# A change to a kernel

A Trainium2 kernel in raw Bass. Each change is traced through the code before it is run; then its result is given, and at the end why.

## The inputs

From the reference program:

~~~python
kernel_name = 'mk_vit_tower_cls_d1_tok_img1024_r4_d35e48'
~~~

The reference program's inputs, by name, type and shape:

~~~text
x: float32 [4, 512, 256, 4]
cls_tok: float32 [1, 1, 256]
L0_tok_W0: float32 [512, 256]
L0_tok_W1: float32 [512, 256]
L0_tok_Wo: float32 [256, 512]
L0_attn_Wq1: float32 [256, 256]
L0_attn_Wq2: float32 [256, 256]
L0_attn_Wk1: float32 [256, 256]
L0_attn_Wk2: float32 [256, 256]
L0_attn_Wv: float32 [256, 512]
L0_attn_Wc: float32 [512, 256]
L0_attn_lq1: float32 [16, 16]
L0_attn_lk1: float32 [16, 16]
L0_attn_lq2: float32 [16, 16]
L0_attn_lk2: float32 [16, 16]
L0_ffn_router_w: float32 [64, 256]
L0_ffn_correction_bias: float32 [64]
L0_ffn_up_w: float32 [64, 256, 128]
L0_ffn_down_w: float32 [64, 128, 256]
L0_ffn_shared_up_w: float32 [256, 512]
L0_ffn_shared_down_w: float32 [512, 256]
~~~

## The kernel

This version passes the check below. Parts that the changes do not touch are left out, as marked.

~~~python
from contextlib import ExitStack
import math
import concourse.bass as bass
from concourse import mybir
ALU = mybir.AluOpType
ACT = mybir.ActivationFunctionType
F32 = mybir.dt.float32
BF16 = mybir.dt.bfloat16
F32R = mybir.dt.float32r
AX_X = mybir.AxisListType.X
LN_EPS = 1e-05
LAMBDA_INIT = 0.8 - 0.6 * math.exp(-0.3 * (2 - 1))
ROUTE_SCALE = 2.5
MASKED = -1.0e30
def wait(eng, sem, value):
    if not (isinstance(value, int) and value <= 0):
        eng.wait_ge(sem, value)
def vit_layer(nc, x, cls_tok, W0, W1, Wo, Wq1, Wq2, Wk1, Wk2, Wv, Wc, lq1, lk1, lq2, lk2,
              router_w, correction_bias, up_w, down_w, shared_up_w, shared_down_w, out):
    B, S, D, E = x.shape
    P = 128
    T = S + 1
# ... lines 23 to 25 left out
    H = lq1.shape[0]
    HS = lq1.shape[1]
    VD = 2 * HS
    HG = P // (2 * HS)
    NG = H // HG
    XT = S // P
    NQ = S // P
    NR = NQ + 1
    rn = [P] * NQ + [T - S]
    N = B * T
# ... lines 36 to 38 left out
    I = up_w.shape[2]
# ... lines 40 to 51 left out
    with ExitStack() as ctx:
        def sb(name, shape, dt=F32):
            return ctx.enter_context(nc.sbuf_tensor(name, shape, dt))
        def sem(name):
            return ctx.enter_context(nc.semaphore(name))
        ps = ctx.enter_context(nc.psum_tensor("ps", [P, 8, 512], F32))
        TC = 3 * HS
        ident = sb("ident", [P, P])
        identb = sb("identb", [P, P], BF16)
        causal = sb("causal", [P, P], BF16)
# ... lines 62 to 71 left out
        unused = sb("unused", [P, 1])
        lam_in = sb("lam_in", [P, 4, H, HS])
        lam_s = sb("lam_s", [P, 2, H])
        neg_lam = sb("neg_lam", [P, H])
        lam_diag = sb("lam_diag", [H, H])
        neg_lam_col = sb("neg_lam_col", [H, 1])
        w0t = sb("w0t", [P, DC, DE])
        w1t = sb("w1t", [P, DC, DE])
        wot = sb("wot", [P, EC, D])
        wq = sb("wq", [P, DC, NG * P])
        wk = sb("wk", [P, DC, NG * P])
        wv = sb("wv", [P, DC, H * VD])
        wc = sb("wc", [P, H * VD // P, D])
        xraw = sb("xraw", [P, XT, D * E])
        xt_tok = sb("xt_tok", [P, DC, S])
        gate = sb("gate", [P, 2, S // 2])
        hid_tok = sb("hid_tok", [P, EC, T])
        h = sb("h", [P, NR, D])
        st6 = sb("st6", [P, NR, 6])
        mv = sb("mv", [P, NR, 2])
        rs = sb("rs", [P, NR])
        xh = sb("xh", [P, 2, D])
# ... lines 94 to 100 stand in the diff
        pr = sb("pr", [P, 2, 2, po[NQ]])
        negm = sb("negm", [P, 2, NQ, 2])
        lsum = sb("lsum", [P, 2, 2, NQ])
        rc = sb("rc", [P, 2, 2, NQ])
        coef = sb("coef", [P, 2, NQ])
        att_t = sb("att_t", [P, po[NQ]])
        yraw = sb("yraw", [P, HG * NQ, VD])
        ytail = sb("ytail", [1, H, VD])
        y = sb("y", [P, HG * NQ, VD])
        ysum = sb("ysum", [P, 2, HG * NQ])
        ysq = sb("ysq", [P, HG * NQ, VD])
        yrs = sb("yrs", [P, HG * NQ])
        yn = sb("yn", [P, NR, H * VD])
        yt = sb("yt", [P, H * VD // P, P])
        o = sb("o", [P, NR, D])
        pt = sb("pt", [TC, T])
        pt2 = sb("pt2", [H, T])
        negt = sb("negt", [TC, 1])
        lt = sb("lt", [TC, 1])
        lt2 = sb("lt2", [H, 1])
        rt = sb("rt", [H, 2])
        ct = sb("ct", [H, 1])
        att_tail = sb("att_tail", [P, NR * H])
        tm = sb("tm", [H, H * VD])
        names = """consts_in wtok_in wattn_in x_in pool_const dve_const setup lam_exp wt_ps wt_even wt_odd
            x_ps x_sb gu_ps gate_sb hid_sb to_ps h_sb st_sb mv_sb veps_sb rs_sb xh_sb xht_ps xht_sb
            qk_ps hi_sb lo_sb qkt_ps qkt_hi qkt_lo qblk_sb v_ps v_sb rp_ps rpq_sb rpk_sb
            ts_ps tmax_sb texp_sb tcopy_sb tstep tatt_sb tt_ps tt_sb tv_ps tm_sb ty_ps ty_sb
            s_ps max_sb exp_sb coef_sb att_sb att_ps attt_even attt_odd pv_ps y_sb
            nstep yc_sb ysq_sb yvar_sb yrs_sb yrs_scaled yn_sb yt_ps yt_sb pc_ps pc_sb h_out o_out""".split()
        sems = {n: sem(n) for n in names}
        (consts_in, wtok_in, wattn_in, x_in, pool_const, dve_const, setup, lam_exp, wt_ps, wt_even, wt_odd,
         x_ps, x_sb, gu_ps, gate_sb, hid_sb, to_ps, h_sb, st_sb, mv_sb, veps_sb, rs_sb, xh_sb, xht_ps, xht_sb,
         qk_ps, hi_sb, lo_sb, qkt_ps, qkt_hi, qkt_lo, qblk_sb, v_ps, v_sb, rp_ps, rpq_sb, rpk_sb,
         ts_ps, tmax_sb, texp_sb, tcopy_sb, tstep, tatt_sb, tt_ps, tt_sb, tv_ps, tm_sb, ty_ps, ty_sb,
         s_ps, max_sb, exp_sb, coef_sb, att_sb, att_ps, attt_even, attt_odd, pv_ps, y_sb,
# ... lines 137 to 140 left out
        BG = 7
        SLOTS = H * NQ
# ... lines 143 to 145 left out
        last_slot = SLOTS - 1 + L_PV
        V_ORDER = (0, NQ, 1, 2, 3)
        NORM_Y = 3
        flat = pr[:, :, :, :].rearrange("p a b n -> p (a b n)")
# ... lines 150 to 153 left out
        for raw, dst in ((w0_raw, w0t), (w1_raw, w1t)):
# ... lines 155 to 163 left out
        def schedule(first, last):
# ... lines 165 to 169 left out
            for sl in range(SLOTS):
# ... lines 171 to 179 left out
            for i in V_ORDER:
                place("v", i, 0)
            for i in range(NR):
                place("yt", i, -1, 2 * NORM_Y)
                place("pc", i, -1)
            for kind in ("tt", "tv", "ty"):
                place(kind, 0, 0)
            for kind, i in token_pieces():
                if kind == "xh" and i == 0:
                    place(kind, i, 1, free[0] + 2 * NQ)
                else:
                    place(kind, i, 1)
            for j in range(2 * NG):
                place("qk", j, 1, 2 * (NQ * (HG * (j // 2 + 1) - 1) - 1))
            if not last:
                at[2 * SLOTS].append(("rp", 0, 1))
                at[2 * SLOTS + 2].append(("rp", 1, 1))
            return at
        prologue = ([(k, i, 0) for k, i in token_pieces()] + [("qk", j, 0) for j in range(2 * NG)]
                    + [("rp", 0, 0), ("rp", 1, 0)])
        plan = schedule(False, False)
        slot_of = {piece: k // 2 for k, at_k in enumerate(plan) for piece in at_k}
# ... lines 202 to 207 stand in the diff
                    "v": (v_sb, t * NR + (i + 1)), "tt": (tt_sb, t + 1), "tv": (tm_sb, t + 1), "ty": (ty_sb, t + 1),
                    "rp": ((rpq_sb, rpk_sb)[i % 2], t * H + (i // 2 + 1)),
                    "yt": (yt_sb, t * NR + (i + 1)), "pc": (pc_sb, t * NR + (i + 1))}[kind]
        block = ctx.enter_context(nc.Block())
        def load_x(sp, b):
            sp.dma_start(xraw[:, :, :], x[b].rearrange("(t p) d e -> p t (d e)", p=P)).then_inc(x_in, 16)
        @block.sync
        def _(sp):
            load_x(sp, 0)
            sp.dma_start(w0_raw, W0.rearrange("(c p) d -> p c d", p=P)).then_inc(wtok_in, 16)
            sp.dma_start(w1_raw, W1.rearrange("(c p) d -> p c d", p=P)).then_inc(wtok_in, 16)
            sp.dma_start(wo_raw, Wo.rearrange("(c p) d -> p c d", p=P)).then_inc(wtok_in, 16)
            for k, w in enumerate((lq1, lk1, lq2, lk2)):
                sp.dma_start(lam_in[:, k, :, :], w.partition_broadcast(P)).then_inc(consts_in, 16)
            sp.dma_start(cls_row[0:1, :], cls_tok.rearrange("a b d -> (a b) d")).then_inc(consts_in, 16)
            for w, dst in (((Wq1, Wq2), wq), ((Wk1, Wk2), wk)):
                for m in range(2):
                    for c in range(DC):
                        sp.dma_start(dst[:, c, :].rearrange("p (j m k) -> p j m k", m=2, k=HS)[:, :, m, :],
                                     w[m][c * P:(c + 1) * P, :].rearrange("p (j k) -> p j k", k=HS)
                                     ).then_inc(wattn_in, 16)
            sp.dma_start(wv[:, :, :], Wv.rearrange("(c p) d -> p c d", p=P)).then_inc(wattn_in, 16)
            sp.dma_start(wc[:, :, :], Wc.rearrange("(c p) d -> p c d", p=P)).then_inc(wattn_in, 16)
            def store(b, ready, src, dst, done):
                for i in range(NR):
                    sp.wait_ge(ready, b * NR + (i + 1))
                    sp.dma_start(dst[bass.ds(b * T + P * i, rn[i]), :], src[0:rn[i], i, :]).then_inc(done, 16)
# ... lines 235 to 240 left out
            with sp.Fori(1, B - 2) as b:
# ... lines 242 to 245 left out
            store(B - 3, pc_sb, o, o_dram, o_out)
            store(B - 1, h_sb, h, h_dram, h_out)
            store(B - 2, pc_sb, o, o_dram, o_out)
            store(B - 1, pc_sb, o, o_dram, o_out)
            sp.wait_ge(h_out, 16 * NR * B)
            sp.wait_ge(o_out, 16 * NR * B)
        @block.gpsimd
        def _(pool):
            nc.gpsimd.memset(ident[:, :], 0.0).then_inc(pool_const, 1)
            nc.gpsimd.memset(causal[:, :], 0.0).then_inc(pool_const, 1)
# ... lines 256 to 263 left out
            nc.gpsimd.affine_select(out=causal[:, :], in_=causal[:, :], compare_op=ALU.is_ge, fill=MASKED,
# ... lines 265 to 271 left out
            nc.gpsimd.tensor_copy(identb[:, :], ident[:, :]).then_inc(pool_const, 1)
# ... lines 273 to 277 left out
                nc.gpsimd.tensor_tensor(rs[:, :], rs[:, :], neg_half[:, 0:NR], ALU.pow).then_inc(rs_sb, 1)
            def head_scale(b, k):
                m = 1 if k == 0 else P
                pool.wait_ge(yc_sb, b * NN + (k + 1))
                nc.gpsimd.tensor_tensor(ysq[0:m, :, :], y[0:m, :, :], y[0:m, :, :], ALU.mult).then_inc(ysq_sb, 1)
                pool.wait_ge(yvar_sb, b * NN + (k + 1))
                nc.gpsimd.tensor_tensor(yrs[0:m, :], ysum[0:m, 1, :], neg_half[0:m, :], ALU.pow).then_inc(yrs_sb, 1)
            def batch(b, first, last):
                if not first:
                    head_scale(b - 1, NG)
                todo = [(centre_slot[k], k) for k in range(NG)]
                if not last:
                    todo.append((slot_of[("to", NR - 1, 1)], None))
                for _, k in sorted(todo, key=lambda e: e[0]):
                    if k is None:
                        norm_scale(b + 1)
                    else:
                        head_scale(b, k)
            norm_scale(0)
            batch(0, True, False)
            with pool.Fori(1, B - 1) as b:
                batch(b, False, False)
            batch(B - 1, False, True)
# ... lines 301 to 307 stand in the diff
                    act.wait_ge(wt_ps, n + 1)
                    nc.scalar.copy(dst, ps[:, n % 8, 0:P]).then_inc(wt_even, 1)
            def piece(kind, i, t, bank):
                src = ps[:, bank, :]
                if kind == "x":
                    act.wait_ge(x_ps, t * DC + (i + 1))
                    wait(act, gu_ps, t * GU)
                    nc.scalar.copy(xt_tok[:, i, :], src).then_inc(x_sb, 1)
                elif kind == "gu":
                    act.wait_ge(gu_ps, t * GU + (i + 1))
                    wait(act, hid_sb, t * GU + max(i - 1, 0))
                    nc.scalar.activation(gate[:, i % 2, :], src[:, 0:S // 2], ACT.Relu).then_inc(gate_sb, 1)
                elif kind == "xh":
                    act.wait_ge(xht_ps, t * NR + (i + 1))
                    wait(act, v_ps, t * NR)
                    nc.scalar.copy(xt[:, :, P * i:P * i + rn[i]],
                                   src[:, 0:DC * rn[i]].rearrange("p (c n) -> p c n", c=DC)).then_inc(xht_sb, 1)
                elif kind == "qk":
                    g = i // 2
                    act.wait_ge(qk_ps, t * (2 * NG) + (i + 1))
                    wait(act, rp_ps, t * (2 * H) - 2 * H + 2 * HG * (g + 1))
                    dst = (qs, ks)[i % 2]
                    nc.scalar.activation(dst[:, 0, g, 0:S], src, ACT.Copy, scale=(HS ** -0.5, 1.0)[i % 2]
                                         ).then_inc(hi_sb, 1)
                elif kind == "qkt":
                    act.wait_ge(qkt_ps, t + 1)
                    wait(act, ts_ps, t)
                    nc.scalar.activation(qs[:, 0, :, S:T].rearrange("p g n -> p (g n)"), src[:, 0:NG], ACT.Copy,
                                         scale=HS ** -0.5)
                    nc.scalar.activation(ks[:, 0, :, S:T].rearrange("p g n -> p (g n)"), src[:, NG:2 * NG], ACT.Copy
                                         ).then_inc(qkt_hi, 1)
                elif kind == "v":
                    m = rn[i]
                    act.wait_ge(v_ps, t * NR + (V_ORDER.index(i) + 1))
                    wait(act, pv_ps, t * SLOTS)
                    wait(act, tv_ps, t)
                    nc.scalar.copy(v[0:m, i, :], src[0:m, :]).then_inc(v_sb, 1)
                elif kind == "rp" and i % 2 == 0:
# ... lines 346 to 352 stand in the diff
                                   src[:, 0:H * VD // P * rn[i]].rearrange("p (c n) -> p c n", n=rn[i])
                                   ).then_inc(yt_sb, 1)
                elif kind == "pc":
                    act.wait_ge(pc_ps, t * NR + (i + 1))
                    nc.scalar.copy(o[0:rn[i], i, :], src[0:rn[i], 0:D]).then_inc(pc_sb, 1)
            def tail_exp(b):
                act.wait_ge(tmax_sb, b + 1)
                wait(act, tatt_sb, b)
                nc.scalar.activation(pt[:, :], ps[0:TC, 0:2, :].rearrange("p k n -> p (k n)")[:, 0:T], ACT.Exp,
                                     bias=negt[:, 0:1], accum_out=lt[:, 0:1]).then_inc(texp_sb, 1)
                act.wait_ge(texp_sb, b + 1)
                wait(act, tt_ps, b)
                nc.scalar.copy(pt2[:, :], pt[2 * HS:3 * HS, :])
                nc.scalar.copy(lt2[:, :], lt[2 * HS:3 * HS, :]).then_inc(tcopy_sb, 1)
            def batch(b, first, last):
                at = schedule(first, last)
                for s in range(last_slot + 1):
                    c = s - L_TURN - 1
                    if c >= 0 and c < SLOTS and c % 2 == 1:
                        i = c % NQ
                        act.wait_ge(att_ps, b * SLOTS + (c + 1))
# ... lines 374 to 380 stand in the diff
                        n, i = divmod(s, NQ)
                        nk = P * (i + 1)
# ... lines 383 to 396 stand in the diff
            batch(0, True, False)
            with act.Fori(1, B - 1) as b:
                batch(b, False, False)
            batch(B - 1, False, True)
            for k in range(2 * NR):
                piece(("yt", "pc")[k % 2], k // 2, B - 1, BG)
        @block.vector
        def _(dve):
            nc.vector.memset(mv[:, :, :], 1.0).then_inc(dve_const, 1)
# ... lines 406 to 411 stand in the diff
            dve.wait_ge(consts_in, 5 * 16)
            nc.vector.tensor_tensor(lam_in[:, 0:2, :, :], lam_in[:, 0:4:2, :, :], lam_in[:, 1:4:2, :, :], ALU.mult
                                    ).then_inc(setup, 1)
            dve.wait_ge(setup, 4)
            nc.vector.tensor_reduce(lam_s[:, :, :], lam_in[:, 0:2, :, :], AX_X, ALU.add).then_inc(dve_const, 1)
            dve.wait_ge(pool_const, 13)
            nc.vector.tensor_reduce(which[:, :, :], ident[:, :].rearrange("p (j m d) -> p j m d", m=2, d=HS), AX_X,
                                    ALU.add).then_inc(setup, 1)
            for qk, places in enumerate((((0, 1), (2, 3)), ((0, 2), (1, 3)))):
                for part in range(2):
                    for j in range(HG):
                        for c in places[part]:
                            cp = nc.vector.tensor_copy(
                                sel[:, qk, part, j, :].rearrange("p (m c d) -> p m c d", m=2, d=HS)[:, :, c, :],
                                ident[:, 2 * HS * j:2 * HS * (j + 1)].rearrange("p (m d) -> p m d", m=2))
            cp.then_inc(setup, 1)
            dve.wait_ge(setup, 6)
            for g in range(NG):
                for m in range(2):
                    cp = nc.vector.tensor_copy(blk[:, g, 2 * HS * m + HG * g:2 * HS * m + HG * (g + 1)],
                                               which[:, :, m])
            cp.then_inc(setup, 1)
# ... lines 434 to 440 left out
            nc.vector.tensor_reduce(neg_lam_col[:, :], lam_diag[:, :], AX_X, ALU.add).then_inc(setup, 1)
            for n, (_, dst) in enumerate(wt_jobs):
                if n % 2 == 1:
                    dve.wait_ge(wt_ps, n + 1)
                    nc.vector.tensor_copy(dst, ps[:, n % 8, 0:P]).then_inc(wt_odd, 1)
            dve.wait_ge(setup, 11)
            def piece(kind, i, t, bank):
                src = ps[:, bank, :]
                if kind == "gu":
# ... lines 450 to 452 left out
                    nc.vector.tensor_tensor(hid_tok[:, c, 1 + S // 2 * half:1 + S // 2 * (half + 1)], gate[:, i % 2, :],
                                            src[:, S // 2:S], ALU.mult).then_inc(hid_sb, 1)
                elif kind == "to":
# ... lines 456 to 458 left out
                    nc.vector.tensor_copy(h[0:m, i, :], src[0:m, 0:D]).then_inc(h_sb, 1)
# ... lines 460 to 466 left out
                elif kind == "qk":
# ... lines 468 to 470 left out
                    nc.vector.scalar_tensor_tensor(out=dst[:, 1, g, 0:S], in0=src, scalar=(HS ** -0.5, 1.0)[i % 2],
                                                   in1=dst[:, 0, g, 0:S].bitcast(F32), op0=ALU.mult,
                                                   op1=ALU.subtract).then_inc(lo_sb, 1)
                elif kind == "qkt":
                    dve.wait_ge(qkt_hi, t + 1)
                    for dst, a, sc in ((qs, 0, HS ** -0.5), (ks, NG, 1.0)):
                        lo = nc.vector.scalar_tensor_tensor(
                            out=dst[:, 1, :, S:T].rearrange("p g n -> p (g n)"), in0=src[:, a:a + NG], scalar=sc,
                            in1=dst[:, 0, :, S:T].bitcast(F32).rearrange("p g n -> p (g n)"), op0=ALU.mult,
# ... lines 480 to 482 left out
                    for part in range(2):
                        for g in range(NG):
                            q = nc.vector.tensor_scalar(qblk[:, part, TC * g:TC * (g + 1)], blk[:, g, :],
                                                        qs[:, part, g, S:T].bitcast(F32), None, ALU.mult)
                    q.then_inc(qblk_sb, 1)
                elif kind == "rp" and i % 2 == 1:
                    n = i // 2
                    dve.wait_ge(rp_ps, t * (2 * H) + (i + 1))
                    wait(dve, s_ps, t * SLOTS + NQ * (n - 1))
                    nc.vector.tensor_copy(k4[:, n % 2, :], src).then_inc(rpk_sb, 1)
                elif kind == "tt":
                    dve.wait_ge(tt_ps, t + 1)
                    nc.vector.tensor_copy(att_tail[:, 0:NQ * H], src[:, 0:NQ * H])
                    nc.vector.tensor_copy(att_tail[0:1, NQ * H:NR * H], src[0:1, NQ * H:NR * H]).then_inc(tt_sb, 1)
                elif kind == "tv":
                    dve.wait_ge(tv_ps, t + 1)
                    nc.vector.tensor_tensor(tm[:, :], own_head[:, :], src[0:H, :], ALU.mult).then_inc(tm_sb, 1)
                elif kind == "ty":
                    dve.wait_ge(ty_ps, t + 1)
                    nc.vector.tensor_copy(ytail[:, :, :].rearrange("p h d -> p (h d)"), src[0:1, :]
# ... lines 503 to 509 left out
            def tail_max(b):
                dve.wait_ge(ts_ps, b + 1)
                nc.vector.tensor_reduce(negt[:, :], ps[0:TC, 0:2, :].rearrange("p k n -> p (k n)")[:, 0:T], AX_X,
                                        ALU.max, negate=True).then_inc(tmax_sb, 1)
# ... lines 514 to 524 left out
            def coefs(b, n):
                dve.wait_ge(exp_sb, b * SLOTS + NQ * (n + 1))
# ... lines 527 to 532 left out
            def take_y(b, n):
                dve.wait_ge(pv_ps, b * SLOTS + NQ * (n + 1))
                nc.vector.tensor_tensor(yraw[:, NQ * (n % HG):NQ * (n % HG + 1), :],
                                        ps[:, YB, 0:NQ * VD].rearrange("p (i d) -> p i d", d=VD),
                                        rc[:, n % 2, 0, :].unsqueeze(2).to_broadcast([P, NQ, VD]), ALU.mult
                                        ).then_inc(y_sb, 1)
            def centre(b, k):
# ... lines 540 to 545 left out
                src = yraw if k else ytail
                nc.vector.tensor_reduce(ysum[0:m, 0, :], src[0:m, :, :], AX_X, ALU.add).then_inc(nstep, 1)
# ... lines 548 to 550 left out
                nc.vector.tensor_tensor(y[0:m, :, :], src[0:m, :, :],
                                        ysum[0:m, 0, :].unsqueeze(2).to_broadcast([m, HG * NQ, VD]), ALU.subtract
                                        ).then_inc(yc_sb, 1)
            def spread(b, k):
# ... lines 555 to 557 left out
                nc.vector.tensor_reduce(ysum[0:m, 1, :], ysq[0:m, :, :], AX_X, ALU.add).then_inc(nstep, 1)
# ... lines 559 to 566 left out
                dve.wait_ge(yrs_scaled, b * NN + (k + 1))
                if k == 0:
                    wait(dve, yt_ps, b * NR)
                    nc.vector.tensor_tensor(yn[0:1, NQ, :].rearrange("p (h d) -> p h d", d=VD), y[0:1, :, :],
                                            yrs[0:1, :].unsqueeze(2).to_broadcast([1, HG * NQ, VD]), ALU.mult
                                            ).then_inc(yn_sb, 1)
                    return
                for j in range(HG):
                    hd = HG * (k - 1) + j
                    last = nc.vector.tensor_tensor(
                        yn[:, 0:NQ, VD * hd:VD * (hd + 1)], y[:, NQ * j:NQ * (j + 1), :],
                        yrs[:, NQ * j:NQ * (j + 1)].unsqueeze(2).to_broadcast([P, NQ, VD]), ALU.mult)
                last.then_inc(yn_sb, 1)
            def batch(b, first, last):
                at = schedule(first, last)
                for s in range(last_slot + 1):
                    c = s - L_TURN - 1
                    if c >= 0 and c < SLOTS and c % 2 == 0:
                        i = c % NQ
                        dve.wait_ge(att_ps, b * SLOTS + (c + 1))
                        wait(dve, pv_ps, b * SLOTS + max(c - NQ + 1, 0))
                        nc.vector.tensor_copy(att_t[:, po[i]:po[i + 1]], ps[:, TP, 0:P * (i + 1)]
                                              ).then_inc(attt_even, 1)
# ... lines 590 to 599 stand in the diff
                        if i == 0:
                            coefs(b, n)
                        cut = slice(po[i], po[i + 1])
                        nc.vector.scalar_tensor_tensor(out=pr[:, n % 2, 0, cut], in0=pr[:, n % 2, 1, cut],
                                                       scalar=coef[:, n % 2, i:i + 1], in1=pr[:, n % 2, 0, cut],
                                                       op0=ALU.mult, op1=ALU.add).then_inc(att_sb, 1)
                    if not last:
                        if s == SLOTS:
                            tail_max(b + 1)
# ... lines 609 to 615 stand in the diff
                        for i in range(NR):
                            if norm_rows[i] == s:
                                normalise(b + 1, i)
                    if not first:
                        if s == 0:
                            centre(b - 1, NG)
                        if s == 1:
                            spread(b - 1, NG)
                        if s == NORM_Y - 1:
                            scale_y(b - 1, NG)
                    for k in range(NG):
                        if s == centre_slot[k]:
                            centre(b, k)
                        if s == centre_slot[k] + 1:
                            spread(b, k)
                        if s == centre_slot[k] + 3:
                            scale_y(b, k)
            for k, (kind, i, t) in enumerate(prologue):
                if kind == "xh":
                    normalise(t, i)
                piece(kind, i, t, k % 4)
            tail_max(0)
            tail_combine(0)
            batch(0, True, False)
            with dve.Fori(1, B - 1) as b:
                batch(b, False, False)
            batch(B - 1, False, True)
            centre(B - 1, NG)
            spread(B - 1, NG)
            scale_y(B - 1, NG)
        @block.tensor
# ... lines 647 to 653 stand in the diff
                nc.tensor.transpose(ps[:, n % 8, 0:P], raw, ident[:, :]).then_inc(wt_ps, 1)
            pe.wait_ge(wt_even, len(wt_jobs) // 2)
            pe.wait_ge(wt_odd, len(wt_jobs) // 2)
            pe.wait_ge(consts_in, 5 * 16)
            pe.wait_ge(setup, 7)
            def take_waits(dst):
                nc.tensor.matmul(dst[0:32, 0:2], ident[:, 0:32], ident[:, 0:2], start=True, stop=True)
            def piece(kind, i, t, bank):
                dst = ps[:, bank, :]
                if kind == "x":
                    pe.wait_ge(x_in, t * 16 + 16)
                    for q in range(XT):
                        xv = xraw[:, q, :].rearrange("p (d e) -> p d e", e=E)[:, i * P:(i + 1) * P, 0]
                        last = nc.tensor.transpose(dst[:, q * P:(q + 1) * P], xv, ident[:, :])
                    last.then_inc(x_ps, 1)
                elif kind == "gu":
                    c, half = divmod(i, 2)
                    cols = slice(S // 2 * half, S // 2 * (half + 1))
                    pe.wait_ge(x_sb, t * DC + DC)
                    for k, w in enumerate((w0t, w1t)):
                        for d in range(DC):
                            last = nc.tensor.matmul(dst[:, S // 2 * k:S // 2 * (k + 1)], w[:, d, c * P:(c + 1) * P],
                                                    xt_tok[:, d, cols], start=(d == 0), stop=(d == DC - 1))
# ... lines 677 to 696 left out
                elif kind == "qk":
# ... lines 698 to 700 left out
                    for d in range(DC):
                        last = nc.tensor.matmul(dst, w[:, d, g * P:(g + 1) * P], xt[:, d, 0:S],
                                                start=(d == 0), stop=(d == DC - 1))
                    last.then_inc(qk_ps, 1)
                elif kind == "qkt":
                    pe.wait_ge(xht_sb, t * NR + NR)
                    for j in range(2 * NG):
                        w, g = ((wq, wk)[j // NG], j % NG)
                        for d in range(DC):
                            last = nc.tensor.matmul(dst[:, j:j + 1], w[:, d, g * P:(g + 1) * P], xt[:, d, S:T],
# ... lines 711 to 718 left out
                elif kind == "rp":
                    n, qk = divmod(i, 2)
                    g, j = divmod(n, HG)
                    src = (qs, ks)[qk]
                    pe.wait_ge(lo_sb, t * (2 * NG) + (2 * g + qk + 1))
                    for part in range(2):
                        last = nc.tensor.matmul(dst, sel[:, qk, part, j, :], src[:, part, g, 0:S],
# ... lines 726 to 745 left out
                elif kind == "yt":
                    m = rn[i]
                    pe.wait_ge(yn_sb, t * NN + NN)
                    if m < P:
                        take_waits(dst)
                    for c in range(H * VD // P):
                        last = nc.tensor.transpose(dst[:, c * m:(c + 1) * m], yn[0:m, i, c * P:(c + 1) * P],
                                                   ident[0:m, 0:m])
                    last.then_inc(yt_ps, 1)
                elif kind == "pc":
                    m = rn[i]
                    pe.wait_ge(yt_sb, t * NR + (i + 1))
                    for c in range(H * VD // P):
                        last = nc.tensor.matmul(dst[0:m, 0:D], yt[:, c, 0:m], wc[:, c, :],
                                                start=(c == 0), stop=(c == H * VD // P - 1))
                    last.then_inc(pc_ps, 1)
            def tail_scores(b):
                wait(pe, exp_sb, b * SLOTS)
                pe.wait_ge(qblk_sb, b + 1)
                pe.wait_ge(lo_sb, b * (2 * NG) + 2 * NG)
                for a, z, bank in ((0, S, 0), (S, T + 1, 1)):
                    for g in range(NG):
                        for k in range(4):
                            last = nc.tensor.matmul(ps[:, bank, 0:z - a], qblk[:, k // 2, TC * g:TC * g + P],
# ... lines 770 to 775 stand in the diff
                if s >= 2:
                    pe.wait_ge(exp_sb, b * SLOTS + (s - 1))
                else:
                    pe.wait_ge(texp_sb, b + 1)
# ... lines 780 to 793 stand in the diff
                pe.wait_ge(att_sb, b * SLOTS + (c + 1))
                wait(pe, attt_even if c % 2 == 0 else attt_odd, b * (SLOTS // 2) + c // 2)
                for j in range(i + 1):
                    last = nc.tensor.transpose(ps[:, TP + c % 2, P * j:P * (j + 1)],
                                               pr[:, n % 2, 0, po[i] + P * j:po[i] + P * (j + 1)], ident[:, :])
                last.then_inc(att_ps, 1)
            def values(b, c):
                n, i = divmod(c, NQ)
                pe.wait_ge(attt_even if c % 2 == 0 else attt_odd, b * (SLOTS // 2) + (c // 2 + 1))
                if c == 0:
                    pe.wait_ge(v_sb, b * NR + NR)
                if i == 0:
                    wait(pe, y_sb, b * H + n)
                for j in range(i + 1):
# ... lines 808 to 820 stand in the diff
                for s in range(last_slot + 1):
                    if s < SLOTS:
                        scores(b, s)
# ... lines 824 to 836 stand in the diff
                    s2, v2 = left(k2, i2, t2)
                    pe.wait_ge(s2, v2)
                if kind == "qkt" and k:
                    pe.wait_ge(wattn_in, (2 * 2 * DC + 2) * 16)
                piece(kind, i, t, k % 4)
            for k2, i2, t2 in prologue[-4:]:
                s2, v2 = left(k2, i2, t2)
                pe.wait_ge(s2, v2)
            tail_scores(0)
# ... lines 846 to 857 stand in the diff
        def sem(name):
            return ctx.enter_context(nc.semaphore(name))
        ps = ctx.enter_context(nc.psum_tensor("ps2", [P, 8, 512], F32))
        ident = sb("ident2", [P, P])
        half = sb("half", [P, NT])
        zeros = sb("zeros", [P, DC * I + D])
        lower = sb("lower", [P, G, G])
        bias = sb("bias", [P, NX])
        rw_raw = sb("rw_raw", [P, D])
        rw_t = sb("rw_t", [P, DC, NX])
        acc = sb("acc", [P, NT, D])
        oacc = sb("oacc", [P, NT, D])
        st6 = sb("st62", [P, NT, 6])
        mv = sb("mv2", [P, NT, 2])
        rs = sb("rs2", [P, NT])
        x2 = sb("x2", [P, 2, D])
        x2t = sb("x2t", [P, DC, N])
        score = sb("score", [P, NT, NX])
        sfc = sb("sfc", [P, NT, NX])
        eq = sb("eq", [P, NT, NX])
        rest = sb("rest", [P, NT, NX])
        g1 = sb("g1", [P, NT, G])
# ... lines 880 to 886 left out
        UPW = slice(0, DC * I)
        DNW = slice(DC * I, WC)
# ... lines 889 to 940 left out
        def _(sp):
# ... lines 942 to 944 left out
            for k, (a, z) in enumerate(chunks):
                for src, dst in ((h_dram, acc), (o_dram, oacc)):
                    sp.dma_start(dst[:, a:z, :], src[P * a:P * z, :].rearrange("(t p) d -> p t d", p=P)
                                 ).then_inc(h2_in[k], 16)
            if full < NT:
                for src, dst in ((h_dram, acc), (o_dram, oacc)):
                    sp.dma_start(dst[0:tn[full], full, :], src[P * full:N, :]).then_inc(h2_in[4], 16)
# ... lines 952 to 982 left out
        def _(pool):
# ... lines 984 to 1015 left out
            for t in range(NT):
                cols = slice(P * t, P * t + tn[t])
# ... lines 1018 to 1039 left out
        def _(act):
            act.wait_ge(rw_ps, 1)
            nc.scalar.copy(rw_t[:, :, :], ps[:, 7, 0:DC * NX].rearrange("p (c n) -> p c n", c=DC)).then_inc(rw_sb, 1)
            for t in range(NT):
                n = tn[t]
                act.wait_ge(x2_ps, t + 1)
                nc.scalar.copy(x2t[:, :, P * t:P * t + n],
                               ps[:, UP + t % 2, 0:DC * n].rearrange("p (c n) -> p c n", c=DC))
                nc.scalar.copy(x2h[:, :, P * t:P * t + n],
                               ps[:, UP + t % 2, 0:DC * n].rearrange("p (c n) -> p c n", c=DC)).then_inc(x2h_sb, 1)
            for t in range(NT):
                act.wait_ge(logit_ps, t + 1)
                act.wait_ge(clear_sb, 2)
                nc.scalar.activation(score[0:tn[t], t, :], ps[0:tn[t], LG + t % 2, 0:NX], ACT.Exp, scale=-1.0
                                     ).then_inc(sig_sb, 1)
            def expert(n, k):
# ... lines 1056 to 1059 left out
                def high(u):
                    act.wait_ge(sq_sb, n * NU + (u + 1))
                    nc.scalar.copy(hid_h[:, k, u0[u]:u0[u + 1]], hid[:, k, u0[u]:u0[u + 1]]).then_inc(hidh_sb, 1)
                for u in range(NU):
                    act.wait_ge(up_ps, n * NU + (u + 1))
                    wait(act, sq_sb, n * NU + max(u - 1, 0))
                    nc.scalar.activation(r[:, u % 2, 0:u0[u + 1] - u0[u]], ps[:, UP + u, 0:u0[u + 1] - u0[u]], ACT.Relu
# ... lines 1067 to 1088 left out
        def _(dve):
# ... lines 1090 to 1126 left out
            def group_scores():
# ... lines 1128 to 1134 left out
                link(nc.vector.tensor_reduce(g1[:, :, :], grp, AX_X, ALU.max))
                link(nc.vector.tensor_tensor(eqg, grp, over(g1[:, :, :], GE), ALU.is_equal))
                link(nc.vector.tensor_reduce(gc[:, :, :], eqg, AX_X, ALU.add))
# ... lines 1138 to 1141 left out
                link(nc.vector.tensor_reduce(g2[:, :, :], resg, AX_X, ALU.max))
# ... lines 1143 to 1146 left out
            def pick_groups():
# ... lines 1148 to 1153 left out
                link(nc.vector.tensor_reduce(gc[:, :, :], eqg, AX_X, ALU.add))
# ... lines 1155 to 1157 left out
            def pick_experts():
# ... lines 1159 to 1166 left out
                link(nc.vector.tensor_reduce(wsum[:, :], eq[:, :, :], AX_X, ALU.add))
# ... lines 1168 to 1173 left out
            def low(n, k):
                for u in range(NU):
                    cols = slice(u0[u], u0[u + 1])
# ... lines 1177 to 1179 left out
            def add(n, k):
                for q in range(NP):
                    dve.wait_ge(down_ps, n * NP + (q + 1))
                    for t in range(2 * q, min(2 * q + 2, NT)):
                        m = tn[t]
                        w = 1.0 if k is None else cur[0:m, k, t:t + 1]
                        last = nc.vector.scalar_tensor_tensor(
                            out=acc[0:m, t, :], in0=ps[0:m, DN + q % 3, D * (t % 2):D * (t % 2 + 1)], scalar=w,
# ... lines 1188 to 1218 left out
        def _(pe):
            pe.wait_ge(pool_c2, 5)
            pe.wait_ge(w_in, 2 * 16)
            for c in range(DC):
                last = nc.tensor.transpose(ps[:, 7, c * NX:(c + 1) * NX], rw_raw[0:NX, c * P:(c + 1) * P],
                                           ident[0:NX, 0:NX])
            last.then_inc(rw_ps, 1)
            for t in range(NT):
# ... lines 1227 to 1230 left out
                for c in range(DC):
                    last = nc.tensor.transpose(ps[:, UP + t % 2, c * n:(c + 1) * n], x2[0:n, t % 2, c * P:(c + 1) * P],
# ... lines 1233 to 1236 left out
            for t in range(NT):
# ... lines 1238 to 1240 left out
                for c in range(DC):
                    last = nc.tensor.matmul(ps[0:n, LG + t % 2, 0:NX], x2t[:, c, P * t:P * t + n], rw_t[:, c, :],
# ... lines 1243 to 1249 left out
            def up(n, slot):
                pe.wait_ge(upl_sb, n + 1)
                for u in range(NU):
                    cols = slice(u0[u], u0[u + 1])
# ... lines 1254 to 1258 left out
                    for c in range(DC):
                        w = slice(I * c, I * (c + 1))
                        pairs += [(wh[:, slot, w], x2h[:, c, cols]), (wh[:, slot, w], x2l[:, c, cols]),
                                  (wl[:, slot, w], x2h[:, c, cols])]
                    products(ps[:, UP + u, 0:u0[u + 1] - u0[u]], pairs).then_inc(up_ps, 1)
            def down(n, k, slot):
                w = DNW
                pe.wait_ge(downl_sb, n + 1)
                for q in range(NP):
# ... lines 1268 to 1272 left out
                    for t in range(2 * q, min(2 * q + 2, NT)):
                        rows = slice(P * t, P * (t + 1))
                        pe.wait_ge(hidl_sb, n * NU + (upto[t] + 1))
                        last = products(ps[:, DN + q % 3, D * (t % 2):D * (t % 2 + 1)],
                                        [(hid_h[:, k, rows], wh[:, slot, w]), (hid_h[:, k, rows], wl[:, slot, w]),
                                         (hid_l[:, k, rows], wh[:, slot, w])])
# ... lines 1279 to 1319 left out
~~~

## The check

Each version is built for the chip and then run in the instruction-level simulator with its race detector on. The run must end, and the outputs must be finite and agree with the reference within bounds. A version can fail by a data race, a semaphore race, a deadlock, NaN or inf, wrong values, a read of memory that it has not written, or a refusal by the build. The simulator fills memory that was never written with NaN and refuses most reads of bytes that still belong to an earlier tile.

## Change 1, to the kernel above

~~~diff
--- before.py
+++ after.py
@@ -94,7 +94,7 @@
         xt = sb("xt", [P, DC, T])
         qs = sb("qs", [P, 2, NG, T + 1], F32R)
         ks = sb("ks", [P, 2, NG, T + 1], F32R)
-        q4 = sb("q4", [P, 2, S], F32R)
+        q4 = sb("q4", [P, 2, 2, S], F32R)
         k4 = sb("k4", [P, 2, S], F32R)
         v = sb("v", [P, NR, H * VD])
         po = [P * i * (i + 1) // 2 for i in range(NQ + 1)]
@@ -202,6 +202,13 @@
         last_piece = [piece for at_k in plan for piece in at_k][-1]
         centre_slot = [slot_of[("ty", 0, 0)] + 1] + [NQ * HG * k + L_PV for k in range(1, NG)]
         norm_rows = [slot_of[("xh", i, 1)] - 1 for i in range(NR)]
+        def bank_of(k):
+            return {(0, 1): 1, (1, 1): 3}.get((k // 2 % NQ, k % 2), BG) if k < 2 * SLOTS else BG
+        def score_view(i):
+            nk, k = P * (i + 1), 2 * (i % 2)
+            if 2 * nk <= 512:
+                return ps[:, k, :].rearrange("p (m n) -> p m n", m=2)[:, :, 0:nk]
+            return ps[:, k:k + 2, 0:nk]
         def left(kind, i, t):
             return {"x": (x_sb, t * DC + (i + 1)), "gu": (hid_sb, t * GU + (i + 1)), "to": (h_sb, t * NR + (i + 1)),
                     "xh": (xht_sb, t * NR + (i + 1)), "qk": (lo_sb, t * (2 * NG) + (i + 1)), "qkt": (qkt_lo, t + 1),
@@ -301,7 +308,7 @@
             head_scale(B - 1, NG)
         @block.scalar
         def _(act):
-            act.wait_ge(dve_const, 5)
+            act.wait_ge(dve_const, 6)
             nc.scalar.activation(lam_s[:, :, :], lam_s[:, :, :], ACT.Exp).then_inc(lam_exp, 1)
             for n, (_, dst) in enumerate(wt_jobs):
                 if n % 2 == 0:
@@ -346,7 +353,10 @@
                     n = i // 2
                     act.wait_ge(rp_ps, t * (2 * H) + (i + 1))
                     wait(act, s_ps, t * SLOTS + NQ * (n - 1))
-                    nc.scalar.copy(q4[:, n % 2, :], src).then_inc(rpq_sb, 1)
+                    for m in range(2):
+                        rows = slice(4 * HS * m, 4 * HS * (m + 1))
+                        q = nc.scalar.copy(q4[rows, n % 2, m, :], src[rows, :])
+                    q.then_inc(rpq_sb, 1)
                 elif kind == "yt":
                     act.wait_ge(yt_ps, t * NR + (i + 1))
                     nc.scalar.copy(yt[:, :, 0:rn[i]],
@@ -374,7 +384,7 @@
                         wait(act, pv_ps, b * SLOTS + max(c - NQ + 1, 0))
                         nc.scalar.copy(att_t[:, po[i]:po[i + 1]], ps[:, TP + 1, 0:P * (i + 1)]).then_inc(attt_odd, 1)
                     for kind, i, dt in at[2 * s]:
-                        piece(kind, i, b + dt, BG)
+                        piece(kind, i, b + dt, bank_of(2 * s))
                     if s == SLOTS // 2 and not first:
                         act.wait_ge(o_out, b * (NR * 16))
                     if s < SLOTS:
@@ -383,14 +393,14 @@
                         act.wait_ge(max_sb, b * SLOTS + (s + 1))
                         wait(act, att_ps, b * SLOTS + (s - 2 * NQ + 1 if n >= 2 else 0))
                         for m in range(2):
-                            e = nc.scalar.activation(pr[:, n % 2, m, po[i]:po[i] + nk], ps[:, 2 * (s % 2) + m, 0:nk],
+                            e = nc.scalar.activation(pr[:, n % 2, m, po[i]:po[i] + nk], score_view(i)[:, m, :],
                                                      ACT.Exp, bias=negm[:, n % 2, i, m:m + 1],
                                                      accum_out=lsum[:, n % 2, m, i:i + 1])
                         e.then_inc(exp_sb, 1)
                     if s == SLOTS + 1 and not last:
                         tail_exp(b + 1)
                     for kind, i, dt in at[2 * s + 1]:
-                        piece(kind, i, b + dt, BG)
+                        piece(kind, i, b + dt, bank_of(2 * s + 1))
             for k, (kind, i, t) in enumerate(prologue):
                 piece(kind, i, t, k % 4)
             tail_exp(0)
@@ -406,6 +416,7 @@
             nc.vector.memset(hid_tok[:, :, 0:1], 0.0).then_inc(dve_const, 1)
             nc.vector.memset(sel[:, :, :, :, :].bitcast(F32), 0.0).then_inc(setup, 1)
             nc.vector.memset(blk[:, :, :], 0.0).then_inc(setup, 1)
+            nc.vector.memset(q4[:, :, :, :].bitcast(F32), 0.0).then_inc(dve_const, 1)
             nc.vector.memset(qblk[:, :, :].bitcast(F32), 0.0).then_inc(setup, 1)
             nc.vector.memset(qs[:, :, :, T:T + 1].bitcast(F32), 0.0).then_inc(dve_const, 1)
             nc.vector.memset(ks[:, :, :, T:T + 1].bitcast(F32), 0.0).then_inc(dve_const, 1)
@@ -590,10 +601,10 @@
                     if s < SLOTS:
                         n, i = divmod(s, NQ)
                         dve.wait_ge(s_ps, b * SLOTS + (s + 1))
-                        nc.vector.tensor_reduce(negm[:, n % 2, i, :], ps[:, 2 * (s % 2):2 * (s % 2) + 2, 0:P * (i + 1)],
-                                                AX_X, ALU.max, negate=True).then_inc(max_sb, 1)
+                        nc.vector.tensor_reduce(negm[:, n % 2, i, :], score_view(i), AX_X, ALU.max, negate=True
+                                                ).then_inc(max_sb, 1)
                     for kind, i, dt in at[2 * s]:
-                        piece(kind, i, b + dt, BG)
+                        piece(kind, i, b + dt, bank_of(2 * s))
                     c = s - L_ATT
                     if c >= 0 and c < SLOTS:
                         n, i = divmod(c, NQ)
@@ -609,7 +620,7 @@
                         if s == SLOTS + 2:
                             tail_combine(b + 1)
                     for kind, i, dt in at[2 * s + 1]:
-                        piece(kind, i, b + dt, BG)
+                        piece(kind, i, b + dt, bank_of(2 * s + 1))
                     if s >= L_PV + NQ - 1 and (s - L_PV) % NQ == NQ - 1:
                         take_y(b, (s - L_PV) // NQ)
                     if not last:
@@ -647,7 +658,7 @@
         def _(pe):
             pe.wait_ge(pool_const, 13)
             pe.wait_ge(wtok_in, 3 * 16)
-            pe.wait_ge(dve_const, 5)
+            pe.wait_ge(dve_const, 6)
             for n, (raw, _) in enumerate(wt_jobs):
                 if n >= 8:
                     pe.wait_ge(wt_even if n % 2 == 0 else wt_odd, n // 2 - 3)
@@ -770,6 +781,13 @@
                                                     ks[:, k % 2, g, a:z], start=(g == 0 and k == 0),
                                                     stop=(g == NG - 1 and k == 3))
                 last.then_inc(ts_ps, 1)
+            before = {}
+            def bank_free(b, bank):
+                if before.get(bank) is not None:
+                    kind, i, dt = before[bank]
+                    ready, value = left(kind, V_ORDER.index(i) if kind == "v" else i, b + dt)
+                    pe.wait_ge(ready, value)
+                    before[bank] = None
             def scores(b, s):
                 n, i = divmod(s, NQ)
                 nk = P * (i + 1)
@@ -780,14 +798,12 @@
                 if i == 0:
                     pe.wait_ge(rpq_sb, b * H + (n + 1))
                     pe.wait_ge(rpk_sb, b * H + (n + 1))
+                bank_free(b, {2: 1, 3: 3}.get(i))
+                dst = score_view(i)
                 for m in range(2):
-                    r = slice(4 * HS * m, 4 * HS * (m + 1))
-                    dst = ps[:, 2 * (s % 2) + m, 0:nk]
-                    nc.tensor.matmul(dst, q4[r, n % 2, P * i:P * (i + 1)], k4[r, n % 2, 0:nk],
-                                     start=True, stop=False, skip_group_check=True)
-                for m in range(2):
-                    last = nc.tensor.matmul(ps[:, 2 * (s % 2) + m, P * i:nk], identb[:, :], causal[:, :],
-                                            start=False, stop=True, skip_group_check=True)
+                    nc.tensor.matmul(dst[:, m, :], q4[:, n % 2, m, P * i:P * (i + 1)], k4[:, n % 2, 0:nk],
+                                     start=True, stop=False)
+                    last = nc.tensor.matmul(dst[:, m, P * i:nk], identb[:, :], causal[:, :], start=False, stop=True)
                 last.then_inc(s_ps, 1)
             def turn(b, c):
                 n, i = divmod(c, NQ)
@@ -808,13 +824,9 @@
                     last = nc.tensor.matmul(ps[:, YB, VD * i:VD * (i + 1)], att_t[:, po[i] + P * j:po[i] + P * (j + 1)],
                                             v[:, j, VD * n:VD * (n + 1)], start=(j == 0), stop=(j == i))
                 last.then_inc(pv_ps, 1)
-            before = [None]
-            def run(kind, i, b, dt, bank=BG):
-                if before[0] is not None:
-                    k2, i2, t2 = before[0]
-                    s2, v2 = left(k2, V_ORDER.index(i2) if k2 == "v" else i2, b + t2)
-                    pe.wait_ge(s2, v2)
-                before[0] = (kind, i, dt)
+            def run(kind, i, b, dt, bank):
+                bank_free(b, bank)
+                before[bank] = (kind, i, dt)
                 piece(kind, i, b + dt, bank)
             def batch(b, first, last):
                 at = schedule(first, last)
@@ -824,13 +836,13 @@
                     if s == SLOTS and not last:
                         tail_scores(b + 1)
                     for kind, i, dt in at[2 * s]:
-                        run(kind, i, b, dt)
+                        run(kind, i, b, dt, bank_of(2 * s))
                     if s >= L_PV:
                         values(b, s - L_PV)
                     if s >= L_TURN and s - L_TURN < SLOTS:
                         turn(b, s - L_TURN)
                     for kind, i, dt in at[2 * s + 1]:
-                        run(kind, i, b, dt)
+                        run(kind, i, b, dt, bank_of(2 * s + 1))
             for k, (kind, i, t) in enumerate(prologue):
                 if k >= 4:
                     k2, i2, t2 = prologue[k - 4]
@@ -846,12 +858,12 @@
             batch(0, True, False)
             kind, i, dt = last_piece
             with pe.Fori(1, B - 1) as b:
-                before[0] = (kind, i, dt - 1)
+                before[BG] = (kind, i, dt - 1)
                 batch(b, False, False)
-            before[0] = (kind, i, dt - 1)
+            before[BG] = (kind, i, dt - 1)
             batch(B - 1, False, True)
             for k in range(2 * NR):
-                run(("yt", "pc")[k % 2], k // 2, B - 1, 0)
+                run(("yt", "pc")[k % 2], k // 2, B - 1, 0, BG)
     with ExitStack() as ctx:
         def sb(name, shape, dt=F32):
             return ctx.enter_context(nc.sbuf_tensor(name, shape, dt))
~~~

### Trace

1. The diff in order:
   - `q4` grows from `[P, 2, S]` to `[P, 2, 2, S]`.
   - `bank_of(k)` and `score_view(i)` are new; they choose PSUM banks for background pieces and scores.
   - The ACT `dve_const` wait goes from 5 to 6.
   - The ACT `rp` copy becomes two 64-row copies into `q4[rows, n % 2, m, :]`.
   - ACT pieces take `bank_of`; Exp reads `score_view(i)[:, m, :]`.
   - DVE gains a memset of `q4` with an increment of `dve_const`; its max and pieces follow the new views.
   - PE: `dve_const` 6, `before` as a dictionary per bank, `bank_free`, scores with 128-row contraction and no `skip_group_check`, `run` with a bank, `before[BG]` around `Fori`.

2. Sizes. `rearrange("p (m c d) -> p m c d", m=2, d=HS)` indexes c up to 3, so 8*HS = 128, HS = 16, HG = 4. `V_ORDER` has five entries, so NQ = 4, S = 512, T = 513. The `v` copy takes a whole 512-column bank, so H*VD = 512, H = 16, SLOTS = 64. `q4` goes from 4096 to 8192 bytes per partition. Several operands have their sizes in omitted lines, so no full total can be formed; the growth is 4 KiB.

3. Who writes every byte of `q4`? The memset covers all of it through `bitcast(F32)`, as the `qs` memset does. The `rp` copy writes rows 0..63 in m=0 and 64..127 in m=1. The other halves keep zero, so a 128-row product with `k4` sums exactly the 64 rows of map m. `k4` is written on all 128 rows by `tensor_copy(k4[:, n % 2, :], src)`, so no NaN meets a zero. Both copies stay on partitions that match their source. The values agree with the former 64-row slices.

4. `dve_const` count: mv, hid_tok, q4, qs, ks memsets and the `lam_s` reduce make 6. ACT and PE wait for 6, the whole total, all from DVE. The last increment, the `lam_s` reduce, is what ACT's first Exp needs, so raising 5 to 6 is required and is done. ACT's first `q4` write follows that wait. No printed line of another engine waits on this semaphore.

5. Can ACT overwrite `q4` while PE reads it? `wait(act, s_ps, t * SLOTS + NQ * (n - 1))`: for n=2, 4 score slots of head 0 are done, the last user of parity 0. For head 0 of the next batch, t*64-4 means heads up to 14 are finished, and 14 is the last of parity 0. Only the second copy increments `rpq_sb`; the Trainium skill's PSUM page calls the ScalarE queue strict FIFO, and the two writes are disjoint. The WAR edge is covered.

6. `score_view`: i=0 gives nk=128, bank 0, columns 0..127 and 256..383. i=1 gives nk=256, bank 2, 0..255 and 256..511. i=2 gives banks 0 and 1, 0..383. i=3 gives banks 2 and 3, 0..511. No matmul crosses a bank. The mask goes to `dst[:, m, P*i:nk]`, 128 columns, within the product's columns. DVE reduces `[P, 2, nk]` into `negm[..., i, :]` of two; ACT reads one m at a time. All three agree.

7. Do two groups in one bank harm each other at i=0 and i=1? PE issues product m=0, mask m=0, product m=1, mask m=1. The second `start=True` clears the bits of the whole bank, as the Trainium skill's PSUM page says, but not the data, and group m=0 is already complete. The mask for m=1 then adds where bits were just set. In the old order, with both starts first, a shared bank would have lost m=0; the loop was reordered accordingly. The mask carrying `stop` covers only the last 128 columns when i ≥ 1, with `skip_group_check` gone. How a group check treats that subset is not in the printed lines; groups themselves do not overlap in any bank, so the code shows no open group at a second start.

8. Bank reuse by scores. Slot s=4 (i=0) writes bank 0, last used by slot 2; `scores` waits `exp_sb >= b*64 + 3`, so Exp of slot 2 is done, and with it the max before it. The same wait clears bank 1 of slot 2. So an odd piece in bank 1 at slot 4 follows the last reader. At slot 5, bank 3 was last used by slot 3, and the wait for 4 finished Exps covers it. At s=0, `texp_sb >= b+1` covers the tail's readers of banks 0 and 1. At s=1, bank 3 of the previous batch's slot 63 is covered because `tail_scores` waited for `exp_sb >= b*64`. In batch 0 the last four prologue pieces are waited for.

9. Do scores overwrite a piece still being read? Slot 6 (i=2) calls `bank_free(b, 1)`, waiting for the final consumer of the piece from slot 4; slot 7 does the same for bank 3. Successive pieces in BG pass through `run`, each freeing its predecessor. For i=0 and 1 the argument is None and `before.get(None)` is None. `tail_scores` at s=64 writes banks 0 and 1: slot 62 already freed bank 1. Consumers use the same `bank_of(2*s+1)`, and even half slots stay in BG on all three engines.

10. State at `Fori`: slots 62 and 63 clear entries 1 and 3, and half slots ≥ 128 return BG, so at the loop edge only BG is pending. `rp` 0 and 1 are placed at 128 and 130, in BG, so `last_piece` is ("rp", 1, 1). Entry at b waits `rpk_sb >= b*16 + 1`. The last batch and the epilogue continue in BG with the traced entry. No stale entry survives.

11. The single chain between successive pieces is gone. Which buffers leaned on it? `gate` has its own `hid_sb` wait; `yt` is protected by PE order, since transposes i+1 follow the reads of pc i, and ACT waits `yt_ps`; `xt` waits for `v_ps`; `qs`/`ks` wait for `rp_ps`; `att_tail` and `tm` depend on later PE increments. The TensorE page says matmuls complete in program order, so these increments imply the earlier reads. The waits of `to`, `normalise` and `ytail` lie partly in omitted lines; the printed ones stand alone.

12. Can the new wait deadlock? At slot 6 PE needs the consumer of slot 4's odd piece. ACT reaches it after Exp 4, DVE after max 4 and delayed work whose PE products belong to slots up to 4, already issued. Neither needs scores 6. The old chain often waited sooner than this.

13. The arithmetic, counts, banks and frees agree. The riskiest access is an odd piece in bank 1 or 3 beside the scores; `bank_free(b, {2: 1, 3: 3}.get(i))` and the `exp_sb` wait close its two sides. The remaining doubt is the group check on partial stops. The forecast is a pass.

Verdict before the run: it passes the check (chance of passing: 80 in 100).

### Result

The version passed the check.

## Why change 1 passed

A near version failed with a data race:

~~~text
PsumBankConflict: PSUM bank conflict (core 0): PE WRITE(ps) and the earlier PE WRITE(ps) both use PSUM bank 0, partitions 0-31, and nothing orders them: the earlier instruction is PE instruction #165 and engine PE is only synchronized with PE instructions through #164. PSUM collision: two Tensor Engine matmuls from different row tiles (stationary operands at SBUF partitions 0 and 64, tiling mode 64x128) write the same PSUM bank quadrant (partitions 0-127 and 0-127) without ordering. The PE array runs different row tiles of one tiling mode concurrently; on trn2 this is NRT error 1004 (PSUM_COLLISION) at 4 or more fp32 columns per matmul and silently wrong sums at 1-2 columns.
[cut]
~~~

From that version to this one (the hunks that bear on the fault; 2 others are left out):

~~~diff
--- before.py
+++ after.py
@@ -95,5 +95,5 @@
         qs = sb("qs", [P, 2, NG, T + 1], F32R)
         ks = sb("ks", [P, 2, NG, T + 1], F32R)
-        q4 = sb("q4", [P, 2, S], F32R)
+        q4 = sb("q4", [P, 2, 2, S], F32R)
         k4 = sb("k4", [P, 2, S], F32R)
         v = sb("v", [P, NR, H * VD])
@@ -354,5 +354,8 @@
                     act.wait_ge(rp_ps, t * (2 * H) + (i + 1))
                     wait(act, s_ps, t * SLOTS + NQ * (n - 1))
-                    nc.scalar.copy(q4[:, n % 2, :], src).then_inc(rpq_sb, 1)
+                    for m in range(2):
+                        rows = slice(4 * HS * m, 4 * HS * (m + 1))
+                        q = nc.scalar.copy(q4[rows, n % 2, m, :], src[rows, :])
+                    q.then_inc(rpq_sb, 1)
                 elif kind == "yt":
                     act.wait_ge(yt_ps, t * NR + (i + 1))
@@ -414,4 +417,5 @@
             nc.vector.memset(sel[:, :, :, :, :].bitcast(F32), 0.0).then_inc(setup, 1)
             nc.vector.memset(blk[:, :, :], 0.0).then_inc(setup, 1)
+            nc.vector.memset(q4[:, :, :, :].bitcast(F32), 0.0).then_inc(dve_const, 1)
             nc.vector.memset(qblk[:, :, :].bitcast(F32), 0.0).then_inc(setup, 1)
             nc.vector.memset(qs[:, :, :, T:T + 1].bitcast(F32), 0.0).then_inc(dve_const, 1)
@@ -798,6 +802,5 @@
                 dst = score_view(i)
                 for m in range(2):
-                    r = slice(4 * HS * m, 4 * HS * (m + 1))
-                    nc.tensor.matmul(dst[:, m, :], q4[r, n % 2, P * i:P * (i + 1)], k4[r, n % 2, 0:nk],
+                    nc.tensor.matmul(dst[:, m, :], q4[:, n % 2, m, P * i:P * (i + 1)], k4[:, n % 2, 0:nk],
                                      start=True, stop=False)
                     last = nc.tensor.matmul(dst[:, m, P * i:nk], identb[:, :], causal[:, :], start=False, stop=True)
~~~

The place that could most easily have broken is the score matmuls at `i == 0` and `i == 1`. There `score_view(i)` puts both maps in one PSUM bank: bank 0 for `i == 0`, bank 2 for `i == 1`.

The near version kept `r = slice(4 * HS * m, 4 * HS * (m + 1))`, so the stationary operand began at partition 0 for m=0 and at 64 for m=1. Those are two row tiles of the 64x128 mode. The message names bank 0 and partitions 0 and 64, which likely are the two maps' score products at `i == 0`; it does not quote their lines.

The rule stands in the message and on the Trainium skill's PSUM page: matmuls from different row tiles may not write one bank at the same time, and software must order them. Queue order does not do that.

The passing version uses `q4[:, n % 2, m, P * i:P * (i + 1)]` and `k4[:, n % 2, 0:nk]`, all 128 partitions, so both products use the full array and there is one row tile. The memset of `q4` zeroes the half that `q4[rows, n % 2, m, :]` never writes, so the longer contraction gives the same sums.

The kernel before the change also used 64-row slices, but `2 * (s % 2) + m` gave each map its own bank.

On a chip. No chip run of this version is shown, and a pass in the simulator leaves that open.

The trace in hindsight. The trace reached a pass without the main risk. Step 3 showed that the zeroed halves keep the sums right, and step 7 checked the bits of a shared bank, but no step asked why the contraction went to 128 rows, namely row tiles in one bank.

Step 9 says "Consumers use the same" `bank_of(2*s+1)` and step 10 says "only BG is pending", which the code bears out. Step 11 cites "matmuls complete in program order"; the message shows that this does not order row tiles, though the passing version has none in these score products.

Step 7's doubt about `stop` on part of the columns is settled: the simulator accepted it. Steps 2 and 11 rested on left-out lines, for the space total and some waits; the pass settles both for the build and the simulator.

To carry over. When a change moves matmul outputs into a shared PSUM bank, check the start partitions and row counts of their stationary operands: products from different row tiles of one tiling mode may not write the same bank quadrant without an ordering beyond the queue.
